# Order of the last attention iteration's small PSUM jobs, the last split of maxima, and the sync queue's block, gate and pad loads in the expert phase

A Trainium2 kernel in raw Bass, reviewed for correctness before it was run.

## The reference

~~~python
import numpy as np
import jax
import jax.numpy as jnp
def _softmax(x, axis=-1):
    return jax.nn.softmax(x, axis=axis)
def _gelu(x):
    return jax.nn.gelu(x, approximate=True)
def _silu(x):
    return jax.nn.silu(x)
def _sigmoid(x):
    return jax.nn.sigmoid(x)
def _layernorm(x, axis=-1, eps=1e-05):
    m = jnp.mean(x, axis=axis, keepdims=True)
    v = jnp.var(x, axis=axis, keepdims=True)
    return (x - m) / jnp.sqrt(v + eps)
def _scatter_add(tgt, idx, src, axis=0):
    return tgt.at[idx].add(src)
def _segment_sum(src, seg, n):
    return jax.ops.segment_sum(src, seg, n)
kernel_name = 'mk_xattn_ffn_d1_seqx_r4_f3a2e8'
def setup_inputs(seed: int=0):
    np.random.seed(seed)
    _w = jnp.asarray
    def _rec_inputs():
        import jax
        import jax.numpy as jnp
        _rk = jax.random.key(seed)
        x = 7.22e-05 + 1 * jax.random.normal(jax.random.fold_in(_rk, 1), (8, 256, 256), jnp.float32)
        _lenS = 256 - jax.random.randint(jax.random.fold_in(_rk, 7), (8,), 0, max(1, 256 // 4) + 1, jnp.int32)
        _lenS2 = 256 - jax.random.randint(jax.random.fold_in(_rk, 8), (8,), 0, max(1, 256 // 4) + 1, jnp.int32)
        _ctx_1024P = jax.random.normal(jax.random.fold_in(_rk, 11), (8, 16, 256), jnp.float32)
        _ctx_1024c = jax.random.dirichlet(jax.random.fold_in(_rk, 511), 0.3 * jnp.ones((16,), jnp.float32), (8, 256))
        _ctx_1024t = jnp.einsum('bsk,bkd->bsd', _ctx_1024c, _ctx_1024P)
        _ctx_1024t = _ctx_1024t * jax.lax.rsqrt(jnp.mean(jnp.square(_ctx_1024t)) + 1e-12) * 0.953939
        ctx_1024 = 4.13588e-05 + 0.999923 * (_ctx_1024t + 0.3 * jax.random.normal(jax.random.fold_in(_rk, 611), (8, 256, 256), jnp.float32))
        _validS = jnp.arange(256)[None, :] < _lenS[:, None]
        _validS2 = jnp.arange(256)[None, :] < _lenS2[:, None]
        _causal = jnp.tril(jnp.ones((256, 256), dtype=bool))
        mask_Bx1x1xS2_fk0 = jnp.where(jnp.broadcast_to(_validS2[:, None, None, :], (8, 1, 1, 256)), 0.0, 1.0).astype(jnp.float32)
        return (x, ctx_1024, mask_Bx1x1xS2_fk0)
    x, ctx_1024, mask_Bx1x1xS2_fk0 = _rec_inputs()
    def _L0_xattn_setup():
        import jax, jax.numpy as jnp
        import numpy as np
        NUM_HEADS = 16
        MODEL_DIM = 256
        DEPTH = MODEL_DIM // NUM_HEADS
        def _split_heads(x):
            B, S, _ = x.shape
            return x.reshape(B, S, NUM_HEADS, DEPTH).transpose(0, 2, 1, 3)
        key = jax.random.key(seed)
        ks = jax.random.split(key, 12)
        B, S, D = (4, 512, MODEL_DIM)
        scale = 1.0 / np.sqrt(D)
        inp = {'query': jax.random.normal(ks[0], (B, S, D), jnp.float32), 'key': jax.random.normal(ks[1], (B, S, D), jnp.float32), 'value': jax.random.normal(ks[2], (B, S, D), jnp.float32), 'mask': jax.random.randint(ks[3], (B, 1, 1, S), 0, 2).astype(jnp.float32), 'Wq': jax.random.normal(ks[4], (D, D), jnp.float32) * scale, 'bq': jnp.zeros((D,), jnp.float32), 'Wk': jax.random.normal(ks[5], (D, D), jnp.float32) * scale, 'bk': jnp.zeros((D,), jnp.float32), 'Wv': jax.random.normal(ks[6], (D, D), jnp.float32) * scale, 'bv': jnp.zeros((D,), jnp.float32), 'Wo': jax.random.normal(ks[7], (D, D), jnp.float32) * scale, 'bo': jnp.zeros((D,), jnp.float32)}
        return inp
    _L0_xattn_all = _L0_xattn_setup()
    _L0_xattn_in = {k: v for k, v in _L0_xattn_all.items() if k in ('Wq', 'bq', 'Wk', 'bk', 'Wv', 'bv', 'Wo', 'bo')}
    del _L0_xattn_all
    def _L0_ffn_setup():
        import jax, jax.numpy as jnp
        import numpy as np
        N_EMBD = 256
        N_EXP = 8
        TOP_K = 2
        CAPACITY = 1024
        D_FF = 3 * N_EMBD
        key = jax.random.key(seed)
        k1, k2, k3, k4 = jax.random.split(key, 4)
        x = jax.random.normal(k1, (8, 512, N_EMBD), dtype=jnp.float32)
        w_gate = jax.random.normal(k2, (N_EMBD, N_EXP), dtype=jnp.float32) * 0.02
        c_fc = jax.random.normal(k3, (N_EXP, N_EMBD, D_FF), dtype=jnp.float32) * 0.02
        c_proj = jax.random.normal(k4, (N_EXP, D_FF // 2, N_EMBD), dtype=jnp.float32) * 0.02
        return {'x': x, 'w_gate': w_gate, 'c_fc': c_fc, 'c_proj': c_proj}
    _L0_ffn_all = _L0_ffn_setup()
    _L0_ffn_in = {k: v for k, v in _L0_ffn_all.items() if k in ('w_gate', 'c_fc', 'c_proj')}
    del _L0_ffn_all
    return {'x': x, 'ctx_1024': ctx_1024, 'mask_Bx1x1xS2_fk0': mask_Bx1x1xS2_fk0, 'L0_xattn_Wq': _L0_xattn_in['Wq'], 'L0_xattn_bq': _L0_xattn_in['bq'], 'L0_xattn_Wk': _L0_xattn_in['Wk'], 'L0_xattn_bk': _L0_xattn_in['bk'], 'L0_xattn_Wv': _L0_xattn_in['Wv'], 'L0_xattn_bv': _L0_xattn_in['bv'], 'L0_xattn_Wo': _L0_xattn_in['Wo'], 'L0_xattn_bo': _L0_xattn_in['bo'], 'L0_ffn_w_gate': _L0_ffn_in['w_gate'], 'L0_ffn_c_fc': _L0_ffn_in['c_fc'], 'L0_ffn_c_proj': _L0_ffn_in['c_proj']}
def reference(x, ctx_1024, mask_Bx1x1xS2_fk0, L0_xattn_Wq, L0_xattn_bq, L0_xattn_Wk, L0_xattn_bk, L0_xattn_Wv, L0_xattn_bv, L0_xattn_Wo, L0_xattn_bo, L0_ffn_w_gate, L0_ffn_c_fc, L0_ffn_c_proj):
    import jax
    import jax.numpy as jnp
    def _L0_xattn_ref(query, key, value, mask, Wq, bq, Wk, bk, Wv, bv, Wo, bo):
        import jax, jax.numpy as jnp
        import numpy as np
        NUM_HEADS = 16
        MODEL_DIM = 256
        DEPTH = MODEL_DIM // NUM_HEADS
        def _split_heads(x):
            B, S, _ = x.shape
            return x.reshape(B, S, NUM_HEADS, DEPTH).transpose(0, 2, 1, 3)
        q = _split_heads(query @ Wq + bq)
        k = _split_heads(key @ Wk + bk)
        v = _split_heads(value @ Wv + bv)
        logits = jnp.einsum('bhqd,bhkd->bhqk', q, k) / jnp.sqrt(jnp.float32(DEPTH))
        logits = logits + mask * -1000000000.0
        attn = jax.nn.softmax(logits, axis=-1)
        ctx = jnp.einsum('bhqk,bhkd->bhqd', attn, v)
        B, H, Sq, d = ctx.shape
        concat = ctx.transpose(0, 2, 1, 3).reshape(B, Sq, H * d)
        return concat @ Wo + bo
    def _L0_ffn_ref(x, w_gate, c_fc, c_proj):
        import jax, jax.numpy as jnp
        import numpy as np
        N_EMBD = 256
        N_EXP = 8
        TOP_K = 2
        CAPACITY = 1024
        D_FF = 3 * N_EMBD
        B, T, d = x.shape
        N = B * T
        xf = x.reshape(N, d)
        scores = jax.nn.softmax(xf @ w_gate, axis=-1)
        weights, idx = jax.lax.top_k(scores, TOP_K)
        flat_e = idx.reshape(-1)
        tok = jnp.repeat(jnp.arange(N), TOP_K)
        oh = jax.nn.one_hot(flat_e, N_EXP, dtype=jnp.int32)
        pos = (jnp.cumsum(oh, axis=0) * oh).sum(-1) - 1
        valid = pos < CAPACITY
        pos_c = jnp.where(valid, pos, 0)
        vmask = valid.astype(x.dtype)[:, None]
        exp_x = jnp.zeros((N_EXP, CAPACITY, d), x.dtype)
        exp_x = exp_x.at[flat_e, pos_c].add(xf[tok] * vmask)
        h = jnp.einsum('ecd,edf->ecf', exp_x, c_fc)
        a, g = jnp.split(h, 2, axis=-1)
        h = jax.nn.silu(a) * g
        exp_out = jnp.einsum('ecf,efd->ecd', h, c_proj)
        gathered = exp_out[flat_e, pos_c]
        w = weights.reshape(-1)[:, None] * vmask
        out = (gathered * w).reshape(N, TOP_K, d).sum(axis=1)
        return out.reshape(B, T, d)
    x = x + _L0_xattn_ref(_layernorm(x, axis=-1), ctx_1024, ctx_1024, mask_Bx1x1xS2_fk0, L0_xattn_Wq, L0_xattn_bq, L0_xattn_Wk, L0_xattn_bk, L0_xattn_Wv, L0_xattn_bv, L0_xattn_Wo, L0_xattn_bo)
    x = x + _L0_ffn_ref(_layernorm(x, axis=-1), L0_ffn_w_gate, L0_ffn_c_fc, L0_ffn_c_proj)
    return x
_drawn_inputs = setup_inputs
def setup_inputs(seed=0):
    import zlib
    import numpy as np
    out = dict(_drawn_inputs(seed))
    spreads = {'L0_xattn_bq': (0.0, 0.386),
     'L0_xattn_bk': (0.0, 0.8),
     'L0_xattn_bv': (0.0, 0.1),
     'L0_xattn_bo': (0.0, 0.1)}
    factors = {'L0_ffn_w_gate': 8.0, 'L0_ffn_c_fc': 8.0, 'L0_ffn_c_proj': 8.0}
    for name, (base, spread) in spreads.items():
        noise = np.random.default_rng([zlib.crc32(name.encode()), seed]).standard_normal(out[name].shape)
        drawn = base * np.exp(spread * noise) if base else spread * noise
        out[name] = jnp.asarray(drawn.astype(out[name].dtype))
    for name, factor in factors.items():
        out[name] = (out[name] * factor).astype(out[name].dtype)
    return out
~~~

## The kernel before

This version passed the check below.

Parts that the change does not touch are left out, as marked.

~~~python
from contextlib import ExitStack
import numpy as np
import concourse.bass as bass
from concourse import mybir
F32 = mybir.dt.float32
BF16 = mybir.dt.bfloat16
U32 = mybir.dt.uint32
I32 = mybir.dt.int32
ALU = mybir.AluOpType
ACT = mybir.ActivationFunctionType
AX = mybir.AxisListType
P = 128
B, S, D, H = 8, 256, 256, 16
DH = D // H
E, TOPK, CAP = 8, 2, 1024
FF = 384
NT = B * S // P
TB = S // P
KC = D // P
FC = FF // P
UNITS = 16
NPROB = 6
QUAD = 4
EPS = 1e-5
MASK_BIG = -1e9
RW = D + 2
PAD_TOK = B * S
REGION = CAP + P
XROWS = E * REGION + 3 * P
SLOT_LOST = 1 << 17
MAXPAIR = (B * S * TOPK // P + E - 1 + 1) // 2
MAXBLK = 2 * MAXPAIR + 2
LATE = 4
AHEAD = 12
KNOWN = B - 2
PEELED = AHEAD
RESTBLK = MAXBLK - AHEAD
MATCH_K = (0, 1, 0)
MATCH_Q = (1, 0, 0)
ROWS3 = 3 * DH
KQ_LOADS = 9
R_MASK = 6 * DH
R_MAX = R_MASK + 3
R_END = R_MAX + 3
AT = {
    "CT": 0, "K": 1, "XT": 5, "Q": 7, "second K": 9, "second Q": 10,
    "lead": 7,
    "NM0": 10, "NM1": 2, "PF": 3, "V": 4, "WO": 6, "X2": 12, "LG": 13, "BO": 12,
    "values": 5,
    "copy rows": 12, "gate exps": 15,
    "split 0": 9, "split 1": 0, "product 0": 13, "product 1": 2, "turn": 3, "slots": 5,
    "residual": 7, "stats2": 8, "stats1": 11, "normalize2": 10, "choice": 14, "counted": 15,
    "gates": 1, "bias": 11, "stats1 of 3": 8,
}
LAST_MISC = {0: [("PF", B - 3)], 1: [("NM1", B - 1)], 3: [("CNT", KNOWN)], 6: [("WO", B - 2)]}
GATES = 4
TAIL_MISC = [("X2", B - 2), ("WO", B - 1), ("LG", B - 2), ("PF", B - 2), ("X2", B - 1),
             ("LG", B - 1), ("PF", B - 1), ("CNT", B)]
MISC_PLAN = (("PF", -2), ("NM1", 0), ("WO", -1), ("V", 1), ("NM0", 1), ("X2", -1), ("LG", -1))
PROJECTION = ("CT", "XT", "Q", "K")
UNREAD = {(B - 3, 9): 0, (B - 3, 11): 1, (B - 2, 0): 2, (B - 2, 9): 3, (B - 2, 11): 4}
ITERATIONS = range(B)
FIRST_MISC = [("CT", 0), ("K", 0), ("XT", 0), ("Q", 0), ("CT", 1), ("XT", 1), ("K", 1), ("Q", 1), ("V", 0), ("NM0", 0)]
AT_FIRST = {"NM0": 13, "split 0": 12, "stats1": 15, "NM1": 5, "V": 7}
AT_SECOND = {"CT": 0, "K": 1, "XT": 2, "Q": 3, "second K": 4, "second Q": 7}
FIRST_MAXIMA = {6: 1, 7: 2, 8: 2, 9: 1, 10: 2, 11: 1, 12: 2, 13: 1, 14: 2, 15: 2}
GROUPS = 4
def place(kind, it):
    return AT_FIRST.get(kind, AT[kind]) if it == 0 else AT[kind]
def row_place(h):
    return h % (H // KC) * KC + h // (H // KC)
def written(m):
    return (m + 1) // 2
def rows_read(m):
    return KQ_LOADS * 16 * (m // 3 + (m % 3 > 0))
def maxima_at(it, u):
    if it + 1 >= B:
        return ()
    if it > 0:
        return (u,)
    first = sum(FIRST_MAXIMA.get(w, 0) for w in range(u))
    return range(first, first + FIRST_MAXIMA.get(u, 0))
def projected(it):
    return (it + 2,) if it < B - 2 else ()
def start_unit(n):
    return UNITS * (n - 2) - AT["lead"]
def projected_at(it, unit, kind):
    if it == 0 and AT_SECOND.get(kind) == unit:
        return [2]
    return [n for n in range(3, B) if start_unit(n) + AT[kind] == UNITS * it + unit]
def second_at(it, unit, kind):
    return projected_at(it, unit, kind)
def misc_at(it, unit):
    if it == B - 1:
        return LAST_MISC.get(unit, [])
    pieces = [(kind, n) for kind in PROJECTION for n in projected_at(it, unit, kind)]
    if it == 0 and unit == AT["BO"]:
        pieces.append(("BO", 0))
    if (it, unit) in UNREAD:
        pieces.append(("UNREAD", UNREAD[it, unit]))
    planned = [(kind, it + rel) for kind, rel in MISC_PLAN if unit == place(kind, it) and 0 <= it + rel]
    return [p for p in planned if p[0] == "NM0"] + pieces + [p for p in planned if p[0] != "NM0"]
MISC_ORDER = FIRST_MISC + [piece for it in ITERATIONS for u in range(UNITS) for piece in misc_at(it, u)] + TAIL_MISC
MISC_NO = {piece: k for k, piece in enumerate(MISC_ORDER)}
# ... lines 105 to 108 left out
def gate_place(t, u):
    return t % GATES if not later(t, PEELED - 1) else u
def two_banks(t):
    return later(t, 5)
def program(nc, x, ctx_in, mask, Wq, bq, Wk, bk, Wv, bv, Wo, bo, w_gate, c_fc, c_proj, out):
# ... lines 114 to 117 left out
    slots = nc.dram_tensor("slots", (XROWS, RW), F32, kind="Internal").ap()
    mparts_d = nc.dram_tensor("mparts_d", (B, 3, S), BF16, kind="Internal").ap()
    kparts_d = [nc.dram_tensor(f"kparts_d{i}", (P, 3, KC, S), BF16, kind="Internal").ap() for i in range(2)]
    qparts_d = [nc.dram_tensor(f"qparts_d{i}", (P, 3, KC, S), BF16, kind="Internal").ap() for i in range(2)]
    with ExitStack() as es:
        def sb(name, shape, dt=F32):
            return es.enter_context(nc.sbuf_tensor(name, shape, dt))
        def sem(name):
            return es.enter_context(nc.semaphore(name))
        bank = [es.enter_context(nc.psum_tensor(f"bank{i}", [P, 512], F32)) for i in range(8)]
        MXB, STB, AVB, MISC = bank[0:2], bank[2:4], bank[4:6], bank[6:8]
        DIRECT = (bank[0], bank[1], bank[4], bank[5])
        X = sb("X", [P, NT, D])
        CX = sb("CX", [P, (3 * TB + 2 * TB) * D])
        C = CX[:, 0:3 * TB * D].rearrange("p (s d) -> p s d", d=D)
        XN = CX[:, 3 * TB * D:].rearrange("p (q t d) -> p q t d", q=2, t=TB)
# ... lines 134 to 137 left out
        QS = wf[:, (E - LATE) * KC * 2 * FF:].bitcast(BF16).rearrange("p (r h s) -> p r h s", r=3, h=H)
        QLAST = CX[:, 0:H * S // 2].bitcast(BF16).rearrange("p (h s) -> p h s", h=H)
        def query_rows(n):
            return QLAST if n == B - 1 else QS[:, n % 3]
        wp = sb("wp", [P, E * FC * D])
        ZSPACE = wp[:, (E - LATE) * FC * D:]
        KZ = ZSPACE[:, 0:2 * KC * S].rearrange("p (i c s) -> p i c s", i=2, c=KC)
        QZ = ZSPACE[:, 2 * KC * S:4 * KC * S].rearrange("p (i c s) -> p i c s", i=2, c=KC)
        MK = ZSPACE[:, 4 * KC * S:4 * KC * S + 2 * S].rearrange("p (i s) -> p i s", i=2)
        WZ = ZSPACE[:, 4 * KC * S + 2 * S:4 * KC * S + 2 * S + 2 * TB * P].rearrange("p (t i q) -> p t i q", t=TB, i=2)
# ... lines 148 to 163 left out
        KF = sb("KF", [P, 2, KC * S]); QF = sb("QF", [P, 2, KC * S])
        KREST = sb("KREST", [P, KC * S]); QREST = sb("QREST", [P, KC * S])
        KP = sb("KP", [P, 3, KC, S], BF16); QP = sb("QP", [P, 3, KC, S], BF16)
        KS = sb("KS", [P, 3, H, S], BF16)
        VA = sb("VA", [P, 2, TB, H, 32])
        PR = sb("PR", [P, NPROB, 512])
        NEG = sb("NEG", [P, 2, TB, H]); NR = sb("NR", [P, TB, 8])
        NMS = sb("NMS", [P, 2, TB, 3, 8], BF16); NMT = sb("NMT", [24, 2, S], BF16)
        AVT = sb("AVT", [P, 16, 32])
        RSUM = sb("RSUM", [P, 16]); AVN = sb("AVN", [P, 16, 2, DH])
        ON = sb("ON", [P, 512])
        R = sb("R", [P, 2, TB, TOPK, RW])
# ... lines 176 to 193 left out
        XG = sb("XG", [P, 2, D])
        GG = sb("GG", [P, GATES, 2])
        LESPACE = KP[:].rearrange("p j c t -> p (j c t)").bitcast(F32)
        LE, LEB = LESPACE[:, 0:RESTBLK * E], LESPACE[:, RESTBLK * E:2 * RESTBLK * E]
        MASKBUF = PR[0:B, 0:3, 0:S]
# ... lines 199 to 202 left out
        def down_bank(t, u):
            return MISC[0] if u == 1 and two_banks(t) else bank[1]
        XTG = XN[:, 1].rearrange("p u (k t) -> p u k t", k=KC)
        UP = [KS[:, i].rearrange("p h s -> p (h s)").bitcast(F32)[:, 0:KC * 2 * FF] for i in (2, 0)]
        SG, HM = KF[:, :, 0:FF], QF[:, :, 0:FF]
        Y = CTt[:, :, 0, :]
# ... lines 209 to 252 left out
        EVACUATED = {"CT": ct_ready, "XT": xt_ready, "K": kf_ready, "Q": qf_ready, "V": v_ready,
                     "NM0": nmt_ready[0], "NM1": nmt_ready[1], "WO": xmid_ready, "X2": x2t_ready,
                     "LG": lg_ready, "BO": bias_ready, "CNT": cnt_read, "PF": pos_read}
        def misc_bank(kind, n):
            return MISC[MISC_NO[kind, n] % 2]
        def wait_misc(eng, kind, n):
            eng.wait_ge(misc_ready, MISC_NO[kind, n] + 1)
        CONST_IDENT = 2
        CONST_ALL = 14
        DVE_CONSTS = 10
# ... lines 263 to 302 left out
        def _(sp):
# ... lines 304 to 362 left out
            def load_weights(it):
                if it < E - LATE:
                    load_up(it)
                for e in range(E - LATE, E):
                    if late_after[e] == it - 1:
                        sp.wait_ge(st_ready, UNITS * it)
                        load_up(e)
                for e in {4: (4, 5), 5: (6, 7)}.get(it, (it,) if it < 4 else ()):
                    sp.dma_start(wp[:, e * FC * D:(e + 1) * FC * D].rearrange("p (k d) -> p k d", k=FC),
                                 c_proj[e].rearrange("(k p) d -> p k d", p=P)).then_inc(we_in, 16)
            def store_rows(n):
                sp.wait_ge(xmid_ready, n + 1)
                sp.dma_start(out_t[n], X[:, TB * n:TB * (n + 1), :]).then_inc(out_stored[n >= KNOWN], 16)
            def mask_rows(n):
                sp.dma_start(KS[R_MASK:R_MAX, n % 3, :, :],
# ... lines 378 to 405 left out
                        sp.wait_ge(kq_in[(n - 2) % 3], rows_read(n - 2))
                    write_keys(n)
                    if n == 2:
                        read_keys(n)
                    write_queries(n)
                    if n > 2:
                        read_keys(n)
                    read_queries(n)
                    if n == B - 1:
                        sp.dma_start(QLAST[R_MASK:R_MAX], QS[R_MASK:R_MAX, 0]).then_inc(kq_in[n % 3], 16)
                if 0 <= it - 1:
                    store_rows(it - 1)
                max_rows(it + 1, 0)
                if it == 0:
                    for m in range(5, B):
                        load_rows(m)
                if it + 4 < B:
                    load_context(it + 4)
                load_weights(it)
            def pad_expert(e):
                row = sp.value_load(pad_at[0:1, e:e + 1], min_val=0, max_val=XROWS - P)
                sp.dma_start(slots[bass.ds(row, P), :], pad_row[:]).then_inc(slots_padded, 16)
            def load_block(t, u):
                row = sp.value_load(table[0:1, 0, bass.ds(t, 1)], min_val=0, max_val=XROWS - P)
                if later(t, 2):
                    sp.wait_ge(tx_ready, t - 1)
                sp.dma_start(XG[:, u, :], slots[bass.ds(row, P), 0:D]).then_inc(xg_in[u], 16)
            def load_gates(t, u):
                row = sp.value_load(table[0:1, 0, bass.ds(t, 1)], min_val=0, max_val=XROWS - P)
                if later(t, PEELED - 1):
                    sp.wait_ge(added[u], (t - u) * 8)
                elif later(t, GATES):
                    sp.wait_ge(added[u], (t - GATES - u) * 8 + 16)
                sp.dma_start(GG[:, gate_place(t, u), :], slots[bass.ds(row, P), D:RW]).then_inc(gg_in[u], 16)
            load_weights(B - 1)
            max_rows(B - 1, 1)
            sp.wait_ge(ahead_ready, 1)
            for i in range(2):
                sp.wait_ge(scattered[i], 16 * TB * TOPK * (KNOWN // 2))
            load_block(0, 0)
            load_block(1, 1)
            for t in range(GATES):
                load_gates(t, t % 2)
            store_rows(B - 2)
            load_block(2, 0)
            load_block(3, 1)
            store_rows(B - 1)
            padded = {8: range(0, 3), 9: range(3, 6), 10: range(6, E)}
            for t in range(4, AHEAD):
                load_block(t, t % 2)
                if t > GATES:
                    load_gates(t - 1, (t - 1) % 2)
                if t == 8:
                    sp.wait_ge(pad_at_ready, 1)
                for e in padded.get(t, ()):
                    pad_expert(e)
            sp.wait_ge(slots_padded, 16 * (E + 1))
            sp.wait_ge(table_ready, 1)
            for i in range(2):
                sp.wait_ge(scattered[i], 16 * TB * TOPK * (B // 2))
            pairs = sp.value_load(npairs[0:1, 0:1], min_val=8, max_val=MAXPAIR)
            last = sp.value_load(npairs[0:1, 1:2], min_val=14, max_val=2 * MAXPAIR - 2) + 1
            for t in range(PEELED, PEELED + 2):
                load_block(t, t % 2)
            with sp.Fori(0, pairs - PEELED // 2) as i:
                for u in range(2):
                    load_block(2 * i + PEELED + 2 + u, u)
                    load_gates(2 * i + PEELED - 1 + u, 1 - u)
            load_gates(last, 1)
            sp.wait_ge(out_stored[0], 16 * KNOWN)
            sp.wait_ge(out_stored[1], 16 * (B - KNOWN))
        @block.gpsimd
        def _(pool):
            def const(ins):
                ins.then_inc(const_step, 1)
                const.n += 1
                pool.wait_ge(const_step, const.n)
            const.n = 0
            def layernorm1(n):
                pool.wait_ge(stats1, TB * (n + 1))
                pool.tensor_scalar(rs1[:, n, :], mv1[:, n, :, 1], EPS, None, ALU.add).then_inc(var1_ready, 1)
                pool.wait_ge(var1_ready, n + 1)
                pool.tensor_tensor(rs1[:, n, :], rs1[:, n, :], mhalf[:], ALU.pow).then_inc(rs1_ready, 1)
            def add_output_bias(n):
                pool.wait_ge(bias_ready, 1)
                pool.wait_ge(xn_ready, TB * (n + 1))
                xs = X[:, TB * n:TB * (n + 1), :]
                pool.tensor_tensor(xs, xs, bob[:].unsqueeze(1).broadcast_to([P, TB, D]), ALU.add).then_inc(xb_ready, 1)
            def layernorm2(n):
                q = n % 2
                pool.wait_ge(stats2, TB * (n + 1))
                pool.tensor_scalar(rs2[:, q, :], mv2[:, q, :, 1], EPS, None, ALU.add).then_inc(var2_ready, 1)
                pool.wait_ge(var2_ready, n + 1)
                pool.tensor_tensor(rs2[:, q, :], rs2[:, q, :], mhalf[:], ALU.pow).then_inc(rs2_ready, 1)
            def scatter_begin(n):
                q = n % 2
                if n >= 2:
                    pool.wait_ge(scattered[q], 16 * TB * TOPK * (n // 2))
                pool.tensor_copy(R[:].bitcast(U32)[:, q, :, :, D + 1],
                                 tok_no[:, TB * n:TB * (n + 1)].unsqueeze(2).broadcast_to([P, TB, TOPK])).then_inc(numbers_ready, 1)
                pool.wait_ge(numbers_ready, n + 1)
                pool.wait_ge(gates_ready, n + 1)
                pool.wait_ge(rows_copied, n + 1)
                pool.wait_ge(slot_ready, n + 1)
            def scatter_rows(n, t):
                for k in range(TOPK):
                    pool.indirect_dma_start(
                        slots, bass.IndirectOffsetOnAxis(ap=slot[:, n % 2, t, k:k + 1], axis=0),
                        R[:, n % 2, t, k, :], None, bounds_check=E * REGION - 1, oob_is_err=False).then_inc(scattered[n % 2], 16)
            def scatter(n):
                scatter_begin(n)
# ... lines 517 to 581 left out
            def add_block(t, u):
                if not later(t, 3):
                    others = (t + 1) // 2 * 16
                else:
                    others = pool.value_load(table[0:1, 3, bass.ds(t, 1)], min_val=16, max_val=16 * MAXPAIR)
                pool.wait_ge(ys_ready, t + 1)
# ... lines 588 to 592 left out
                pool.indirect_dma_start(out_rows, bass.IndirectOffsetOnAxis(ap=GG[:, gate_place(t, u), 1:2].bitcast(U32), axis=0), Y[:, u, :], None,
                                        bounds_check=last_row, oob_is_err=False,
                                        compute_op=ALU.add).then_inc(added[u], 16)
            pool.wait_ge(out_stored[0], 16 * KNOWN)
            for t in range(2):
                add_block(t, t % 2)
# ... lines 599 to 601 left out
            scatter(B - 1)
            for t in range(4, PEELED):
                add_block(t, t % 2)
            pool.wait_ge(out_stored[1], 16 * (B - KNOWN))
            pool.wait_ge(table_ready, 1)
            pairs = pool.value_load(npairs[0:1, 0:1], min_val=8, max_val=MAXPAIR)
            with pool.Fori(0, pairs - PEELED // 2) as i:
                for u in range(2):
                    add_block(2 * i + PEELED + u, u)
            for u in range(2):
                pool.wait_ge(added[u], pairs * 16)
        @block.scalar
        def _(act):
# ... lines 615 to 624 left out
            def evacuate(kind, n):
# ... lines 626 to 628 left out
                if kind in ("CT", "XT"):
                    dst, ready = (CTt, ct_ready) if kind == "CT" else (XTt, xt_ready)
                    if n >= 2:
                        wait_misc(act, "V" if kind == "CT" else "Q", n - 2)
                    act.activation(dst[:, q].rearrange("p c s -> p (c s)"), src[:], ACT.Copy).then_inc(ready, 1)
                elif kind in ("K", "Q"):
                    dst, bias, scale, done, ready = ((KF, bkc, 1.0, kp_ready, kf_ready) if kind == "K" else
                                                     (QF, bq4, 0.25, qp_ready, qf_ready))
                    if n == 2 and kind == "K":
# ... lines 638 to 651 left out
                    ins.then_inc(ready, 1)
                elif kind in ("NM0", "NM1"):
                    half = int(kind[2])
                    if n >= 2:
# ... lines 656 to 666 left out
            def first_part(kind, n):
                q = n % 2
                full, parts, ready, copied, done = ((KF, KP, kf_ready, kd_out, kp0_ready) if kind == "K" else
                                                    (QF, QP, qf_ready, qd_out, qp0_ready))
                act.wait_ge(ready, n + 1)
# ... lines 672 to 717 left out
            for it in ITERATIONS[:-1]:
                for u in range(UNITS):
# ... lines 720 to 722 left out
                    for kind, n in misc_at(it, u):
                        if kind in ("CT", "XT", "K", "Q", "V", "X2") or kind in ("NM0", "NM1") and n > 0:
                            evacuate(kind, n)
                        if kind in ("K", "Q"):
                            first_part(kind, n)
                    for n in second_at(it, u, "second K"):
                        second_of_keys(n)
                    if u == AT["copy rows"] and 0 <= it - 1:
                        copy_rows(it - 1)
                    if it == 1 and u == 2:
                        pad_tail()
                    if u == AT["gate exps"] and 0 <= it - 1:
                        router_exponentials(it - 1)
            for u in range(UNITS):
                exponentials(B - 1, u)
                for kind, n in misc_at(B - 1, u):
                    if kind == "NM1":
                        evacuate(kind, n)
            up_at = act.alloc_register("up_at")
# ... lines 742 to 770 left out
            router_exponentials(B - 1)
            for t in range(4, PEELED):
                silu(t, t % 2)
                if t + 2 == AHEAD:
                    act.wait_ge(table_ready, 1)
                copy_up(t + 2, t % 2)
            pairs = act.value_load(npairs[0:1, 0:1], min_val=8, max_val=MAXPAIR)
            with act.Fori(0, pairs - PEELED // 2) as i:
                for u in range(2):
                    silu(2 * i + PEELED + u, u)
                    copy_up(2 * i + PEELED + 2 + u, u)
        @block.tensor
        def _(pe):
            def take_bank(kind, n):
                k = MISC_NO[kind, n]
                if k >= 2 and MISC_ORDER[k - 2][0] != "UNREAD":
                    before_kind, m = MISC_ORDER[k - 2]
                    count = {"LG": TB * (m + 1), "CNT": 1}.get(before_kind, m + 1)
                    pe.wait_ge(EVACUATED[before_kind], count)
                return MISC[k % 2]
# ... lines 791 to 796 left out
            def misc(kind, n):
# ... lines 798 to 804 left out
                elif kind in ("K", "Q"):
                    w, src, ready = (wk, CTt, ct_ready) if kind == "K" else (wq, XTt, xt_ready)
                    pe.wait_ge(ready, n + 1)
                    if n == 0 and kind == "K":
# ... lines 809 to 825 left out
                elif kind == "V":
# ... lines 827 to 833 left out
                    ins.then_inc(misc_ready, 1)
                elif kind in ("NM0", "NM1"):
                    half = int(kind[2])
                    pe.wait_ge(neg_split[half], n + 1)
# ... lines 838 to 840 left out
                    if n == 0:
                        for i in range(2):
                            for t in range(TB):
                                ins = pe.transpose(dst[:, i * S + t * P:i * S + (t + 1) * P], WZ[:, t, i, :], ident[:])
                    for t in range(TB if n > 0 else 0):
                        ins = pe.transpose(dst[0:24, t * P // 2:(t + 1) * P // 2].bitcast(BF16),
                                           NMS[:, half, t].rearrange("p j h -> p (j h)"), identb[:])
                    ins.then_inc(misc_ready, 1)
                elif kind == "BO":
# ... lines 850 to 854 left out
                    ins.then_inc(misc_ready, 1)
                elif kind == "WO":
                    pe.wait_ge(norm_done, n + 1)
                    if n == 0:
# ... lines 859 to 868 left out
                elif kind == "LG":
# ... lines 870 to 875 left out
                    ins.then_inc(misc_ready, 1)
                elif kind == "CNT":
                    pe.wait_ge(chosen_ready, 2 * n)
                    dst = take_bank(kind, n)
                    pe.matmul(dst[:, 0:E], onesb[:], chosen[:, n, 0, :], start=True, stop=True).then_inc(misc_ready, 1)
                elif kind == "PF":
                    pe.wait_ge(chosen_ready, 2 * n + 1)
                    dst = take_bank(kind, n)
# ... lines 884 to 926 left out
            def values(n, quad):
# ... lines 928 to 935 left out
                for c in range(TB):
                    for j in range(4):
                        slot_no = (s + (TB * (j // 2) + c if n > 0 else 2 * c + j // 2)) % NPROB
                        ins = pe.matmul(AVB[quad // 2][32 * j:32 * j + 32, (quad % 2) * S:(quad % 2 + 1) * S],
                                        VA[:, n % 2, c, 4 * quad + j, :], PR[:, slot_no, (j % 2) * S:(j % 2 + 1) * S],
# ... lines 941 to 977 left out
            for it in ITERATIONS:
                for u in range(UNITS):
# ... lines 980 to 985 left out
                    if it == 0 and u == 2:
                        direct_maxima(1, 1)
                    if u >= AT["values"] and (u - AT["values"]) % QUAD == 0:
                        values(it, (u - AT["values"]) // QUAD)
                    if u == AT["values"] % QUAD and 0 <= it - 1:
                        values(it - 1, UNITS // QUAD - 1)
                    for kind, n in misc_at(it, u):
# ... lines 993 to 1005 left out
            def hidden(t, u):
# ... lines 1007 to 1010 left out
                for g in range(2):
                    for c in range(FC):
                        for k in range(KC):
                            ins = pe.matmul(bank[2 + 2 * u + g][:, c * P:(c + 1) * P],
                                            UP[u][:, (k * 2 + g) * FF + c * P:(k * 2 + g) * FF + (c + 1) * P], XTG[:, u, k, :],
                                            start=k == 0, stop=k == KC - 1)
                    ins.then_inc(h_ready if g else ha_ready, 1)
            def down(t, u):
                off = at(down_at[u], (E - 1) * FC * D)
# ... lines 1020 to 1042 left out
            misc("X2", B - 2)
            misc("WO", B - 1)
            pe.wait_ge(av_taken, 2 * B)
            hidden(1, 1)
# ... lines 1047 to 1051 left out
            turn_rows(3, 1)
            misc("PF", B - 2)
            down(1, 1)
            load_down_at(2, 0)
# ... lines 1056 to 1062 left out
            turn_rows(5, 1)
            misc("PF", B - 1)
            misc("CNT", B)
            down(3, 1)
            load_down_at(4, 0)
            for t in range(5, PEELED):
                step(t, t % 2)
            pe.wait_ge(table_ready, 1)
            pairs = pe.value_load(npairs[0:1, 0:1], min_val=8, max_val=MAXPAIR)
            last = pe.value_load(npairs[0:1, 1:2], min_val=14, max_val=2 * MAXPAIR - 2) + 1
            with pe.Fori(0, pairs - PEELED // 2) as i:
                for u in range(2):
                    step(2 * i + PEELED + u, u)
            down(last, 1)
        @block.vector
        def _(dve):
# ... lines 1079 to 1123 left out
            def queries_by_head(c):
                dve.wait_ge(qf_ready if c else q_half, 1)
                for i in range(2):
                    dve.tensor_scalar(QZ[:, i, c, :], QF[:, 0, c * S:(c + 1) * S], own_head[:, i:i + 1],
# ... lines 1128 to 1160 left out
            def place_max(c):
                if c == 0:
                    dve.wait_ge(wz_zero, 1)
                else:
                    wait_misc(dve, "NM0", 0)
                dve.wait_ge(mx_reduced, 8 * (c + 1))
# ... lines 1167 to 1170 left out
            def add_max(c):
                wait_misc(dve, f"NM{c}", 0)
                both = misc_bank(f"NM{c}", 0)[:].rearrange("p (i s) -> p i s", i=2)
                dve.tensor_tensor(QZ[:, :, c, :], both, QZ[:, :, c, :], ALU.add).then_inc(nmt_ready[c], 1)
            def split_max(n, half):
                neg = NEG[:, n % 2, :, 8 * half:8 * half + 8]
                dve.wait_ge(mx_reduced, UNITS * n + 8 * (half + 1))
# ... lines 1178 to 1192 left out
            def turn_product(n):
                if n >= 1:
                    wait_misc(dve, "WO", n - 1)
                dve.transpose(ON[:], AVN[:].rearrange("p b i d -> p (b i d)")).then_inc(norm_done, 1)
                dve.wait_ge(norm_done, n + 1)
# ... lines 1198 to 1209 left out
            def residual(n):
                wait_misc(dve, "WO", n)
                dve.wait_ge(xb_ready, n + 1)
                xs = X[:, TB * n:TB * (n + 1), :].rearrange("p t d -> p (t d)")
                dve.tensor_tensor(xs, misc_bank("WO", n)[:], xs, ALU.add).then_inc(xmid_ready, 1)
            def route_choice(n):
                q = n % 2
# ... lines 1217 to 1231 left out
            def route_counted(n):
                q = n % 2
                if n >= 2:
                    wait_misc(dve, "PF", n - 2)
                dve.tensor_tensor(sel[:, q], oh[:, :, 0, :], oh[:, :, 1, :], ALU.add).then_inc(sel_ready, 1)
                dve.wait_ge(sel_ready, n + 1)
# ... lines 1238 to 1251 left out
            def route_slots(n):
                q = n % 2
                wait_misc(dve, "PF", n)
                earlier = misc_bank("PF", n)[:, 0:TB * E].rearrange("p (t e) -> p t e", e=E)
                dve.tensor_tensor(ohp[:], earlier.unsqueeze(2).broadcast_to([P, TB, TOPK, E]), oh[:], ALU.mult).then_inc(pos_read, 1)
                dve.wait_ge(pos_read, n + 1)
# ... lines 1258 to 1272 left out
            def blocks_table(first, n, extra, done):
# ... lines 1274 to 1277 left out
                if extra is not None:
                    link(dve.tensor_scalar(btmp[:, 0:n], btmp2[:, 0:n], extra, None, ALU.add))
                at = (btmp2 if extra is None else btmp)[:, 0:n]
                link(dve.tensor_scalar(bcl[:, 0:n], bexp[:, 0:n], float(E - 1), None, ALU.min))
                link(dve.tensor_scalar(table[:, 0, first:first + n], at, float(P), None, ALU.mult))
# ... lines 1283 to 1288 left out
            def ahead_table():
                link(dve.memset(taken[:], 0.0))
                wait_misc(dve, "CNT", KNOWN)
                dve.tensor_scalar(cnt[:], misc_bank("CNT", KNOWN)[:, 0:E], float(CAP), float(1 - P), ALU.min, ALU.add).then_inc(cnt_read, 1)
                dve.wait_ge(cnt_read, 1)
                link(dve.tensor_tensor(cmp8[:], cnt[:].unsqueeze(2).broadcast_to([P, E, E]), blk_lim[:], ALU.is_gt))
# ... lines 1295 to 1302 left out
            def rest_counts():
                wait_misc(dve, "CNT", B)
                link(dve.tensor_scalar(cnt[:], misc_bank("CNT", B)[:, 0:E], float(CAP), None, ALU.min))
                dve.scalar_tensor_tensor(out=pad_at[:], in0=expert_no[:], scalar=float(REGION), in1=cnt[:],
                                         op0=ALU.mult, op1=ALU.add).then_inc(pad_at_ready, 1)
# ... lines 1308 to 1330 left out
            place_max(1)
            dve.wait_ge(const_step, CONST_ALL)
            dve.tensor_copy(beforeb[:], before[:]).then_inc(dve_const, 1)
            dve.tensor_copy(onesb[:], ones[:]).then_inc(dve_const, 1)
            dve.tensor_copy(expert_no[:], iota_i[:, 0:E]).then_inc(dve_const, 1)
            dve.tensor_copy(blk_lim[:].rearrange("p a b -> p (a b)"), iota_i[:, 8:72]).then_inc(dve_const, 1)
            dve.tensor_scalar(tri[:].rearrange("p a b -> p (a b)"), iota_i[:, 72:136], 0.0, None, ALU.is_ge).then_inc(dve_const, 1)
            dve.tensor_copy(blk_no[:], iota_i[:, 136:136 + RESTBLK]).then_inc(dve_const, 1)
            dve.tensor_copy(pair_lim[:], iota_i[:, 192:192 + RESTBLK // 2]).then_inc(dve_const, 1)
            dve.tensor_copy(other16[:], iota_i[:, 212:212 + MAXBLK]).then_inc(dve_const, 1)
            dve.memset(chosen[:, 0, 0, :], 0.0).then_inc(dve_const, 1)
            dve.wait_ge(dve_const, DVE_CONSTS)
            add_max(1)
            for it in ITERATIONS[:-1]:
                for u in range(UNITS):
                    for w in maxima_at(it, u):
                        reduce_max(it + 1, w)
                    if u == AT["split 1"] and it > 0:
                        split_max(it, 1)
                    if u == AT["gates"] and 0 <= it - 2:
                        route_gates(it - 2)
                    if u == AT["product 1"] and 0 <= it - 1:
                        normalize_product(it - 1, 1)
                    if u == AT["turn"] and 0 <= it - 1:
                        turn_product(it - 1)
                    if u == AT["slots"] and 0 <= it - 2:
                        route_slots(it - 2)
                    if u == place("split 0", it):
                        split_max(it + 1, 0)
                    if u == AT["residual"] and 0 <= it - 1:
                        residual(it - 1)
                    if u == AT["stats2"] and 0 <= it - 1:
                        stats2_of(it - 1)
                    if u == AT["normalize2"] and 0 <= it - 1:
                        normalize2(it - 1)
                    if it == 0 and u == AT["stats1 of 3"]:
                        stats1_of(3)
                    if u == place("stats1", it) and it + 4 < B:
                        stats1_of(it + 4)
                    if u == AT["bias"] and it == 0:
                        bias_columns()
                    if u == AT["BO"] and it == 0:
                        total_bias()
                    if u == AT["product 0"]:
                        normalize_product(it, 0)
                    if u == AT["choice"] and 0 <= it - 1:
                        route_choice(it - 1)
                    if u == AT["counted"] and 0 <= it - 1:
                        route_counted(it - 1)
            split_max(B - 1, 1)
            route_gates(B - 3)
            route_slots(B - 3)
            normalize_product(B - 2, 1)
            turn_product(B - 2)
            ahead_table()
            residual(B - 2)
            normalize_product(B - 1, 0)
            stats2_of(B - 2)
            def rows_copy(t, u):
                dve.wait_ge(tx_ready, t + 1)
                if later(t, 2):
                    dve.wait_ge(h_ready, t - 1)
                dve.tensor_copy(XTG[:, u].rearrange("p k t -> p (k t)"), bank[0][:, 0:D]).then_inc(txe_ready, 1)
            def gated(t, u):
                dve.wait_ge(sg_ready, t + 1)
                dve.wait_ge(h_ready, t + 1)
                if later(t, 2):
                    dve.wait_ge(y_ready, t - 1)
                dve.tensor_tensor(HM[:, u, :], bank[3 + 2 * u][:, 0:FF], SG[:, u, :], ALU.mult).then_inc(hm_ready, 1)
            def weigh(t, u):
                dve.wait_ge(y_ready, t + 1)
                dve.wait_ge(gg_in[u], (t - u) * 8 + 16)
                if later(t, 2):
                    dve.wait_ge(added[u], (t - u) * 8)
                dve.tensor_scalar(Y[:, u, :], down_bank(t, u)[:, 0:D], GG[:, gate_place(t, u), 0:1], None, ALU.mult).then_inc(ys_ready, 1)
            def step(t, u):
                rows_copy(t + 1, 1 - u)
                gated(t, u)
                weigh(t - 1, 1 - u)
            rows_copy(0, 0)
            normalize2(B - 2)
            normalize_product(B - 1, 1)
            turn_product(B - 1)
            rows_copy(1, 1)
            gated(0, 0)
            residual(B - 1)
            stats2_of(B - 1)
            rows_copy(2, 0)
            gated(1, 1)
            normalize2(B - 1)
            weigh(0, 0)
            route_choice(B - 2)
            route_counted(B - 2)
            rows_copy(3, 1)
            gated(2, 0)
            weigh(1, 1)
            route_gates(B - 2)
# ... lines 1428 to 1444 left out
            rest_pairs()
            for t in range(8, PEELED):
                step(t, t % 2)
            pairs = dve.value_load(npairs[0:1, 0:1], min_val=8, max_val=MAXPAIR)
            last = dve.value_load(npairs[0:1, 1:2], min_val=14, max_val=2 * MAXPAIR - 2) + 1
            with dve.Fori(0, pairs - PEELED // 2) as i:
                for u in range(2):
                    step(2 * i + PEELED + u, u)
            weigh(last, 1)
INPUTS = ["x", "ctx_1024", "mask_Bx1x1xS2_fk0", "L0_xattn_Wq", "L0_xattn_bq", "L0_xattn_Wk", "L0_xattn_bk",
          "L0_xattn_Wv", "L0_xattn_bv", "L0_xattn_Wo", "L0_xattn_bo", "L0_ffn_w_gate", "L0_ffn_c_fc", "L0_ffn_c_proj"]
def kernel(**inputs):
# ... lines 1457 to 1460 left out
    for name in INPUTS:
        a = np.ascontiguousarray(inputs[name])
        arrays[f"in_{name}"] = a
        args.append(nc.dram_tensor(f"in_{name}", a.shape, mybir.dt.from_np(a.dtype), kind="ExternalInput").ap())
    out = nc.dram_tensor("out_0", (B, S, D), F32, kind="ExternalOutput").ap()
# ... lines 1466 to 1469 left out
~~~

## The change

The change shortens stalls around the hand-over from attention to the experts. The second half of the last batch's maxima is split at the end of iteration B-2, so the tensor engine can turn it at once, and the position job of batch B-3 moves two units later. On the sync queue, each gate load is issued one block later so that its wait on an earlier add no longer holds back the next row load. The pad rows start at block 7 and go out two experts per block.

~~~diff
--- before.py
+++ after.py
@@ -51,9 +51,9 @@
     "split 0": 9, "split 1": 0, "product 0": 13, "product 1": 2, "turn": 3, "slots": 5,
     "residual": 7, "stats2": 8, "stats1": 11, "normalize2": 10, "choice": 14, "counted": 15,
     "gates": 1, "bias": 11, "stats1 of 3": 8,
 }
-LAST_MISC = {0: [("PF", B - 3)], 1: [("NM1", B - 1)], 3: [("CNT", KNOWN)], 6: [("WO", B - 2)]}
+LAST_MISC = {1: [("NM1", B - 1)], 2: [("PF", B - 3)], 3: [("CNT", KNOWN)], 6: [("WO", B - 2)]}
 GATES = 4
 TAIL_MISC = [("X2", B - 2), ("WO", B - 1), ("LG", B - 2), ("PF", B - 2), ("X2", B - 1),
              ("LG", B - 1), ("PF", B - 1), ("CNT", B)]
 MISC_PLAN = (("PF", -2), ("NM1", 0), ("WO", -1), ("V", 1), ("NM0", 1), ("X2", -1), ("LG", -1))
@@ -449,25 +449,25 @@
             store_rows(B - 2)
             load_block(2, 0)
             load_block(3, 1)
             store_rows(B - 1)
-            padded = {8: range(0, 3), 9: range(3, 6), 10: range(6, E)}
             for t in range(4, AHEAD):
                 load_block(t, t % 2)
-                if t > GATES:
-                    load_gates(t - 1, (t - 1) % 2)
-                if t == 8:
+                if t == 7:
                     sp.wait_ge(pad_at_ready, 1)
-                for e in padded.get(t, ()):
+                for e in range(2 * (t - 7), 2 * (t - 6)) if 7 <= t < 7 + E // 2 else ():
                     pad_expert(e)
+                if t > GATES + 1:
+                    load_gates(t - 2, t % 2)
             sp.wait_ge(slots_padded, 16 * (E + 1))
             sp.wait_ge(table_ready, 1)
             for i in range(2):
                 sp.wait_ge(scattered[i], 16 * TB * TOPK * (B // 2))
             pairs = sp.value_load(npairs[0:1, 0:1], min_val=8, max_val=MAXPAIR)
             last = sp.value_load(npairs[0:1, 1:2], min_val=14, max_val=2 * MAXPAIR - 2) + 1
-            for t in range(PEELED, PEELED + 2):
-                load_block(t, t % 2)
+            load_block(PEELED, PEELED % 2)
+            load_gates(PEELED - 2, PEELED % 2)
+            load_block(PEELED + 1, (PEELED + 1) % 2)
             with sp.Fori(0, pairs - PEELED // 2) as i:
                 for u in range(2):
                     load_block(2 * i + PEELED + 2 + u, u)
                     load_gates(2 * i + PEELED - 1 + u, 1 - u)
@@ -1374,11 +1374,12 @@
                     if u == AT["product 0"]:
                         normalize_product(it, 0)
                     if u == AT["choice"] and 0 <= it - 1:
                         route_choice(it - 1)
+                    if u == AT["counted"] and it == B - 2:
+                        split_max(B - 1, 1)
                     if u == AT["counted"] and 0 <= it - 1:
                         route_counted(it - 1)
-            split_max(B - 1, 1)
             route_gates(B - 3)
             route_slots(B - 3)
             normalize_product(B - 2, 1)
             turn_product(B - 2)
~~~

## The check

The check is the build for the chip, then a run in the instruction-level simulator with its race detector on. The run must end, and the outputs must be finite and agree with the reference within bounds. The ways it can end:

A. it passes
B. a data race: two accesses to the same memory (SBUF, PSUM or DRAM) that nothing orders, a PSUM bank conflict among them
C. a semaphore race: a wait that different increments can meet, or an increment or clear that is not ordered with a wait and can change what the wait sees
D. deadlock or hang: instructions wait on each other for ever, whether the build finds the cycle, the simulator stops, or the run times out
E. NaN or inf turns up in an output or on the way
F. wrong values: finite, but they differ from the reference by more than the check allows
G. a read of memory that was never written or still holds another tile's data, or an access out of bounds
H. the build refuses the kernel: no space, an operand or instruction that the hardware rules do not allow, or a check of the builder such as low-precision accumulation
I. the chip stops the program with an error

## The review, before the run

**MISC banks.** `LAST_MISC` now yields NM1(7), PF(5), CNT(6), WO(6) instead of PF(5), NM1(7), CNT(6), WO(6). Only PF(5) and NM1(7) swap numbers and therefore banks; every later job keeps its parity. The `take_bank` waits on job k-2 become:
- NM1(7) waits for X2(5): `x2t_ready` >= 6, from ACT at iteration 6, unit 12.
- PF(5) waits for LG(5): `lg_ready` >= 12. It also waits for `chosen_ready` >= 11, which follows `route_choice(5)`.
- CNT(6) waits for NM1(7): `nmt_ready[1]` >= 8. ACT gives this after `exponentials(7, 1)`.
- WO(6) waits for PF(5): `pos_read` >= 6, from `route_slots(5)`, which precedes `turn_product(6)`. WO(6) already needs that product.

Each bank's reader is covered. PE, ACT and DVE take their bank and count from the same `MISC_NO`, so writers and readers agree. A PSUM collision would need an uncovered reader (the Trainium skill, "PSUM — Partial Sum Buffer"), and none appears.

**Cycles around the new order.** `route_slots(5)` now needs PE through unit 2. PE through unit 2 needs `neg_split[1]` >= 8, and `split_max(7, 1)` comes earlier in DVE order than before. `values(6, 3)` at unit 1 needs only finished exponentials. CNT at unit 3 waits for ACT's NM1 evacuation, which needs PE only through unit 1. No cycle.

**Moved split.** `split_max(7, 1)` waits for `mx_reduced` >= 16*7+16 = 128. `reduce_max(7, 15)` runs earlier in the same unit, so this can be met. The order of split calls, (6,1), (7,0), (7,1), is unchanged. NM1(6), the previous reader of that half of `NMS`, was issued at unit 2 of iteration 6. `route_counted(5)` only moves behind it. `route_gates(5)` now follows `route_counted(5)` directly; part of its body is not shown, so an implicit ordering there cannot be fully excluded.

**Gate loads.** Before the loop, 0 to 3; in the peeled loop t = 6..11 gives 4 to 9; then 10 explicitly; the Fori starts at 11. None is missing or doubled, and t-2 keeps the parity of t. Waits: gates 4 need `added[0]` >= 16, gates 9 need `added[1]` >= 48, gates 10 need `added[0]` >= 64, which is blocks 0, 2, 4 and 6. Each frees `GG[t % 4]` from block t-4. Gates 11 in place 1 need `added[1]` >= 80, so block 9 is finished. The totals on `gg_in` are unchanged.

**Gates 10 behind the table waits.** `table_ready` comes by `rest_pairs()`, before DVE step 8. `scatter(B - 1)` precedes Pool's `add_block(4)`. Neither needs gates 10, which `weigh(10)` first uses in step 11.

**Pads.** t = 7, 8, 9, 10 gives experts 0-1, 2-3, 4-5, 6-7: all eight. `slots_padded` still reaches 16*(E+1). Pad rows begin at each expert's final capped count. Blocks 0 to 11 are full by the known counts and scatters land below the count, so the rows are disjoint. The old order already left pads unordered against `scatter(B - 1)`.

**Least trusted place.** `sp.wait_ge(pad_at_ready, 1)` now stands before `load_gates(5)` and `load_block(8)`; it used to follow gates 7 and block 8. DVE must therefore reach `rest_counts()` before `weigh(5)` (step 6) and before `rows_copy(8)` (step 7), or SP and DVE wait on each other. The call is in lines not shown. PE issues CNT(8) after `turn_rows(5, 1)` and before `down(3, 1)`. ACT runs `router_exponentials(B - 1)` before `silu(4)`. Both put the last batch's routing around DVE step 4, so `rest_counts()` most likely sits directly after it or after step 5. Step 5 itself needs block 6 and gates 4, both issued before the wait, so either position works. Only a call after step 6 would hang.

**Numerics.** No arithmetic, shape or dtype changes.

Chances: A 0.81, B 0.04, C 0.02, D 0.09, E 0.005, F 0.02, G 0.005, H 0.01, I 0.00.

Forecast: A

## The result

The version failed with a semaphore race.

~~~text
SemaphoreRace: SP (I-600) increments semaphore 211:gg_in0 from 48 to 64 and is not ordered after DVE (I-6025)'s wait for it >= 48, which can be met by SP (I-479) (incremented it to 48) and also by this update: on hardware the wait may pass after either.
~~~

## The repair

A later version passed the same check. Against the failing version:

~~~diff
--- before.py
+++ after.py
@@ -444,35 +444,35 @@
                 sp.wait_ge(scattered[i], 16 * TB * TOPK * (KNOWN // 2))
             load_block(0, 0)
             load_block(1, 1)
             for t in range(GATES):
                 load_gates(t, t % 2)
             store_rows(B - 2)
             load_block(2, 0)
             load_block(3, 1)
             store_rows(B - 1)
+            padded = {t: range(2 * (t - 7), 2 * (t - 6)) for t in range(7, 7 + E // 2)}
             for t in range(4, AHEAD):
                 load_block(t, t % 2)
                 if t == 7:
                     sp.wait_ge(pad_at_ready, 1)
-                for e in range(2 * (t - 7), 2 * (t - 6)) if 7 <= t < 7 + E // 2 else ():
+                for e in padded.get(t, ()):
                     pad_expert(e)
-                if t > GATES + 1:
-                    load_gates(t - 2, t % 2)
+                if t > GATES:
+                    load_gates(t - 1, (t - 1) % 2)
             sp.wait_ge(slots_padded, 16 * (E + 1))
             sp.wait_ge(table_ready, 1)
             for i in range(2):
                 sp.wait_ge(scattered[i], 16 * TB * TOPK * (B // 2))
             pairs = sp.value_load(npairs[0:1, 0:1], min_val=8, max_val=MAXPAIR)
             last = sp.value_load(npairs[0:1, 1:2], min_val=14, max_val=2 * MAXPAIR - 2) + 1
-            load_block(PEELED, PEELED % 2)
-            load_gates(PEELED - 2, PEELED % 2)
-            load_block(PEELED + 1, (PEELED + 1) % 2)
+            for t in range(PEELED, PEELED + 2):
+                load_block(t, t % 2)
             with sp.Fori(0, pairs - PEELED // 2) as i:
                 for u in range(2):
                     load_block(2 * i + PEELED + 2 + u, u)
                     load_gates(2 * i + PEELED - 1 + u, 1 - u)
             load_gates(last, 1)
             sp.wait_ge(out_stored[0], 16 * KNOWN)
             sp.wait_ge(out_stored[1], 16 * (B - KNOWN))
         @block.gpsimd
         def _(pool):
~~~

## Which parts matter

Each of these was run through the same check:

- only the part of the repair at lines 453 to 453 (from `for t in range(4, AHEAD):`) of the failing version: failed with a semaphore race, as before
- only the part of the repair at lines 467 to 469 (from `load_block(PEELED, PEELED % 2)`) of the failing version: failed with a semaphore race, as before
- the repair without its part at lines 457 to 460 (from `for e in range(2 * (t - 7), 2 * (t - 6)) if 7 <= t < 7 + E // 2 else (`) of the failing version: failed with a semaphore race, as before
- the repair without its part at lines 467 to 469 (from `load_block(PEELED, PEELED % 2)`) of the failing version: failed with a data race ("RaceCondition: Single-core race (core 0) / WRITE(GG) without proper synchronization with prior op WRITE(GG) that updates gg_in0 to 96, but this WRITE only waited on gg_in0 >= 80. Both are SDMA packets (numbered per (queue, engine) ring, over the whole run, in the order their producers registered them): prior is packets on HWDGE queue of SP (qSPDynamicHW) engines 0,1,2,3,4,5,6,7,8,9,10,11,12,13,14,15 (#189 on engine 0); current is packets on HWDGE queue of SP (qSPDynamicHW) engines 0,1,2,3,4,5,6,7,8,9,10,11,12,13,14,15 (#191 on engine 0): same ring (engin")

## Why

**What the message counts.** `load_gates(t, u)` adds 16 to `gg_in[u]`. Gates 0, 2, 4 and 6 take `gg_in0` to 16, 32, 48 and 64. `weigh(t, u)` waits `dve.wait_ge(gg_in[u], (t - u) * 8 + 16)`, which is 48 for block 4. The wait is therefore `weigh(4, 0)`, I-479 is the load of gates 4, and I-600 is the load of gates 6.

**Nothing puts gates 6 after that wait.** For t = 6, `sp.wait_ge(added[u], (t - GATES - u) * 8 + 16)` asks for 32, so blocks 0 and 2 are added. That frees place 2 of `GG` but says nothing of block 4. In the failing order gates 6 follow `load_block(8, 0)`, whose `sp.wait_ge(tx_ready, t - 1)` asks for 7. That means rows 6 are turned. If the unprinted step keeps the form of `step(t, u)`, `rows_copy(6)` waits on that turn and stands ahead of `weigh(4)`. The `pad_at_ready` wait at t = 7 also stands ahead of gates 6; since the report finds no order, `rest_counts()` must come before `weigh(4)` in the unprinted DVE lines. The wait may still be open when gates 6 count.

**Why the earlier order passed.** It had the same weak `added` wait. What matters here is the place of gates 4 in the SP queue:

- Before: block 5, gates 4, block 6, gates 5, block 7, gates 6.
- Failing: block 5, block 6, gates 4, block 7, pads 0-1, gates 5, block 8, pads 2-3, gates 6.

`weigh(4)` follows `rows_copy(6)`, so block 6 has landed. The Trainium skill, "DMA: Bandwidth & Descriptors", states that a completion increment lands only after all earlier writes of that DMA engine. Both loads span 128 rows, hence all 16 engines. In the old order block 6's arrival therefore implies that gates 4 have counted. `gg_in0` is already at least 48 when DVE asks, and a later update cannot decide the wait. With gates 4 issued behind block 6 that implication is gone, and gates 4 and 6 can share the semaphore in flight.

The message from the run without lines 467-469 fits this reading. There SP is credited with `gg_in0 >= 80`, although the printed waits reach only `added[0] >= 64`. Block 10's arrival implying gates 8 would supply the 80.

**The repair.** The decisive part is lines 457 to 460: `load_gates(t - 1, (t - 1) % 2)` under `if t > GATES:` puts each gate load back ahead of the block load two numbers higher. The repair without that part still has the semaphore race.

Lines 467 to 469 must go with it. Left in, gates 10 load once in the loop at t = 11 and again explicitly. Both write place 2 of `GG`, and the run reports exactly that: a write to `GG` after one that took `gg_in0` to 96. That part alone leaves the race as it was. The `padded` dictionary alone does nothing; it only restates the same expert ranges.

The repair cures the fault rather than hiding it, given the ring rule above. It does not strengthen the `added` wait, so the peeled part still depends on queue order. Making gates t wait for `added[u] >= (t - u) * 8`, as the loop does, would order them after `weigh(t - 2)` directly (not run).

The changed `LAST_MISC`, the earlier `split_max(B - 1, 1)` and the pads from t = 7 all remain in the passing version. They do not cause the fault by themselves.

**Not settled.** The checker's rule is not printed, nor are the body of `turn_rows` and DVE's lines for `weigh(4)`. The ring-order account is inferred, and it agrees with every run shown.

## On a chip

It could do harm. The Trainium skill, "DMA: Bandwidth & Descriptors", reports that two DMAs in flight on one semaphore can fill each other's count, so `weigh(4)` could pass at 48 with part of gates 4 missing and scale some rows by the gates of block 0, which used the same place. Several DMAs stand between the two loads, so it would probably be rare; nothing shown measures it.

## The review in hindsight

The "Gate loads" paragraph counted loads, parity and reuse: "Each frees `GG[t % 4]` from block t-4", then closed with "The totals on `gg_in` are unchanged." That assumed that right totals and a free place make the semaphore safe. It did not ask whether gates t+2 can count on `gg_in[u]` while `weigh(t)` still waits for gates t.

The review's own number showed the gap. Waiting only for block t-4 leaves block t-2 open, so for gates 6 the `weigh(4)` wait is uncovered. The next question was what had covered it before. Writing out the SP order around block 6, old against new, shows gates 4 moving from ahead of block 6 to behind it.

The place it trusted least, the earlier `pad_at_ready` wait, is kept at t = 7 in the passing repair. Its clearance of the banks and of the moved split also held.

## What to carry to other kernels

When DMA loads that can be in flight together on one semaphore are moved in a queue, check each wait twice: has the load it names certainly landed by then, or is the next load on that semaphore certainly issued after the wait? A guard that frees a buffer four loads back does not answer either question when the semaphore is shared every second load. Queue order against a neighbouring load may be the hidden ordering, so write the old and new issue orders side by side. When a peeled load is moved, move its epilogue copy too, or it may be issued twice or not at all.
